# A change to a kernel

A Trainium2 kernel in raw Bass. Each change is traced through the code before it is run; then its result is given, and at the end why.

## The inputs

The reference program's inputs, by name, type and shape:

~~~text
x: float32 [4, 512, 512]
ctx_512: float32 [4, 512, 128]
L0_attn_Wq: float32 [512, 512]
L0_attn_Wk: float32 [512, 512]
L0_attn_Wv: float32 [512, 512]
L0_attn_Wo: float32 [512, 512]
L0_attn_gate: float32 [1, 16, 1, 1]
L0_xattn_Wq: float32 [128, 128]
L0_xattn_Wk: float32 [128, 128]
L0_xattn_gamma_raw: float32 []
L0_ffn_w_cls: float32 [64, 512]
L0_ffn_bias: float32 [64]
L0_ffn_w_gate_up: float32 [32, 512, 512]
L0_ffn_w_down: float32 [32, 256, 512]
L1_attn_w_q: float32 [512, 512]
L1_attn_w_k: float32 [512, 512]
L1_attn_w_v: float32 [512, 512]
L1_attn_w_o: float32 [512, 512]
L1_xattn_Wq: float32 [512, 512]
L1_xattn_Wkv_expand: float32 [1024, 128]
L1_xattn_Wout: float32 [512, 512]
L1_ffn_W1: float32 [2048, 512]
L1_ffn_W2: float32 [512, 2048]
L1_ffn_W3: float32 [2048, 512]
~~~

## The kernel

This version passes the check below. Parts that the changes do not touch are left out, as marked.

~~~python
from contextlib import ExitStack, contextmanager
from dataclasses import dataclass
import concourse.bass as bass
from concourse import mybir
ALU = mybir.AluOpType
ACT = mybir.ActivationFunctionType
AX = mybir.AxisListType
F32 = mybir.dt.float32
F32R = mybir.dt.float32r
BF16 = mybir.dt.bfloat16
I32 = mybir.dt.int32
U32 = mybir.dt.uint32
P = 128
B, S, D = 4, 512, 512
T = B * S
NT = S // P
NC = D // P
H, HD = 16, 32
HID = 2048
HC = P // HD
L = 128
# ... lines 22 to 48 left out
def constants(nc, env):
    with semaphores(nc) as take, ExitStack() as ctx:
# ... lines 51 to 69 stand in the diff
        def _(dve):
            dve.wait_ge(done, 6)
            dve.tensor_copy(env.ident_r[:], ident[:]).then_inc(copied, 1)
            dve.wait_ge(copied, 1)
def load_weights(nc, env, tag, jobs, also=None, pool_aside=None, dve_aside=None):
    stages = [(n, r) for n, (w, _, _) in enumerate(jobs) for r in range(w.shape[0] // 512)]
    with semaphores(nc) as take, ExitStack() as ctx:
        sem = lambda n: take(f"{tag}_{n}")
        raw = ctx.enter_context(nc.sbuf_tensor(f"{tag}_raw", [P, 2, NT, 512], F32))
        ps = ctx.enter_context(nc.psum_tensor(f"{tag}_ps", [P, 8, 512], F32))
        loaded = [sem(f"loaded{i}") for i in range(2)]
        turned, high_done, low_done, plain_done = sem("turned"), sem("high_done"), sem("low_done"), sem("plain_done")
        assert all(low is not None for _, _, low in jobs[:-1]) and jobs[-1][1].shape[1] <= 8
        block = ctx.enter_context(nc.Block())
        banks = []
# ... lines 85 to 128 left out
    def __init__(self, nc, sem, per, start=None):
        self.sem, self.per, self.start = sem, per, per if start is None else start
# ... lines 131 to 139 left out
def attention_layers(nc, env, tag, x_in, x_mid, x_out, wqT, wkT, wvT, woT, routed, ctx_in, cross_wq, cross_wkv, cross_wo, xs_all, got, w13T, w2_mixed, late_out):
    LAYERS = 2
    ALL = LAYERS * B
    G = ALL * NC
    QUAD, PAIRS, STACKS, KROWS = HC, 2 * NT, 3, 3 * HD
    with semaphores(nc) as take, ExitStack() as ctx:
        def sb(name, shape, dtype=F32):
            return ctx.enter_context(nc.sbuf_tensor(f"{tag}_{name}", shape, dtype))
        def sem(name):
            return take(f"{tag}_{name}")
# ... lines 150 to 242 left out
        probs = sb("probs", [P, 2, QUAD, S])
# ... lines 244 to 254 left out
        def place(*key):
            turn[key] = len(turn)
        STEPS = range(1 - NC, G + 2)
        UNITS = {(1, 1): ("o", 0), (1, 4): ("o", 1), (1, 6): ("x", 0), (2, 3): ("v", 0), (3, 3): ("v", 1)}
        def has(g):
            return 0 <= g < G
# ... lines 261 to 296 left out
        def banks(key, lo=0, hi=512):
            n = turn[key] % 3
            return ps[:, 2 * n:2 * n + 2, lo:hi]
        def bank(key, i, lo=0, hi=512, rows=P):
            return ps[0:rows, 2 * (turn[key] % 3) + i, lo:hi]
# ... lines 302 to 304 left out
        LAST = (ALL - 1, 1)
# ... lines 306 to 312 left out
        def free(key):
            return drained[turn[key] % 3]
        def wait_drained(eng, *key):
            eng.wait_ge(free(key), turn[key] // 3 + 1)
# ... lines 317 to 403 left out
            def claim(*key):
                if turn[key] >= 3:
                    pe.wait_ge(free(key), turn[key] // 3)
                return key
# ... lines 408 to 713 left out
        def _(pool):
# ... lines 715 to 726 left out
            for g in STEPS:
# ... lines 728 to 744 left out
                if g % NC == 0 and 1 <= g // NC + 1 < ALL:
# ... lines 746 to 752 stand in the diff
    with semaphores(nc) as take, ExitStack() as ctx:
        def sb(name, shape, dtype=F32):
            return ctx.enter_context(nc.sbuf_tensor(f"{tag}_{name}", shape, dtype))
        def sem(name):
            return take(f"{tag}_{name}")
        def pair(name, shape):
            return sb(f"{name}_hi", shape, F32R), sb(f"{name}_lo", shape, F32R)
        wqT, wkT, wvT, woT = pair("wq", [P, NC, D]), pair("wk", [P, NC, D]), pair("wv", [P, NC, D]), sb("wo", [P, NC, D])
# ... lines 761 to 796 left out
        part = sb("part", [P, 4, S], F32R)
        qk = sb("qk", [P, STACKS, 2, QUAD, S], F32R)
# ... lines 799 to 811 stand in the diff
        OUT_AT = {(0, PAIRS): 0, (1, 1): 1, (1, 3): 2, (1, 5): 3}
        VALUES_AT = {(2, 0): 0, (2, PAIRS): 1}
        def has(g):
            return 0 <= g < G
        def chunk(g):
            return CHUNKS[g % NC]
# ... lines 818 to 826 left out
        def linear_unit(g, s, first):
# ... lines 828 to 835 stand in the diff
# ... lines 836 to 840 left out
        def spare(m):
            return turn2 if m % 2 == 0 else turn1
# ... lines 843 to 848 stand in the diff
                    place("kq", g, s)
# ... lines 850 to 864 left out
            if g % 2 and has(g + 3):
                place("p", g + 3)
                place("p", g + 4)
            if out_unit(g, PAIRS):
# ... lines 869 to 874 stand in the diff
        def bank(key, i, lo=0, hi=512, rows=P):
            return ps[0:rows, 2 * (turn[key] % 3) + i, lo:hi]
        drained = [sem(f"drained{i}") for i in range(3)]
        stack_in, mx_in = [sem(f"stack_in{i}") for i in range(STACKS)], sem("mx_in")
        res_in, res_out, const_in = sem("res_in"), sem("res_out"), sem("const_in")
        ones_set, rows_set, gates = sem("ones_set"), sem("rows_set"), sem("gates")
        xT_ready, xT_hi, p_ready, v_ready = sem("xT_ready"), sem("xT_hi"), sem("p_ready"), sem("v_ready")
        mul1, rot1, mul2, mul3, rot2 = sem("mul1"), sem("rot1"), sem("mul2"), sem("mul3"), sem("rot2")
# ... lines 883 to 885 left out
# ... lines 886 to 891 stand in the diff
            eng.wait_ge(free(key), turn[key] // 3 + 1)
# ... lines 893 to 901 stand in the diff
# ... lines 902 to 914 left out
            for g in STEPS:
# ... lines 916 to 922 left out
                if c == 1 and b >= 1:
                    store(b - 1, 0)
# ... lines 925 to 930 stand in the diff
# ... lines 931 to 935 left out
        def _(pe):
            def claim(*key):
                if turn[key] >= 3:
                    pe.wait_ge(free(key), turn[key] // 3)
                return key
# ... lines 941 to 1036 left out
            def outputs(b, t):
                pe.wait_ge(o_done, NC * (b + 1))
                key = claim("o", b, t)
# ... lines 1040 to 1045 stand in the diff
                    if linear_unit(g, s, 3) is not None:
# ... lines 1047 to 1070 left out
                if out_unit(g, PAIRS):
# ... lines 1072 to 1077 stand in the diff
                t, w = s // 2, s % 2
# ... lines 1079 to 1084 stand in the diff
                src = turn1 if m % 2 == 0 else raw[1]
                act.wait_ge(rot1 if m % 2 == 0 else rot2, m // 2 + 1)
# ... lines 1087 to 1104 left out
            def maxima_rows(g):
                wait_drained(act, "mx", g)
# ... lines 1107 to 1115 stand in the diff
                for s in range(PAIRS):
# ... lines 1117 to 1151 left out
                    if turn_unit(g, s) is not None:
                        b = turn_unit(g, s)
# ... lines 1154 to 1159 stand in the diff
                    feature_exp(g + 3)
                if g % 2 and has(g + 3):
                    for i in range(2):
                        act.wait_ge(p_ready, g + 3 + i + 1)
# ... lines 1164 to 1169 stand in the diff
                t, w = s // 2, s % 2
# ... lines 1171 to 1174 left out
            def maxima_rows(g):
# ... lines 1176 to 1181 left out
                dve.tensor_tensor(mrow[:, 1, :], first, mrow[:, 0, :].bitcast(F32), ALU.subtract).then_inc(free(("mx", g)), 1)
            def reciprocals(g, t):
# ... lines 1184 to 1190 stand in the diff
                dve.tensor_tensor(turn1[:], raw[0][:], table(cosT, m), ALU.mult).then_inc(mul1, 1)
# ... lines 1192 to 1196 left out
            def feature(m):
                dve.wait_ge(feat_exp, m + 1)
                dve.wait_ge(feat_relu, m + 1)
# ... lines 1200 to 1206 stand in the diff
                dve.tensor_tensor(heads(spare(m)[:, 1, P:2 * P]), bank(("m", m), 1, P, P + HD).rearrange("p (o w) -> p o w", o=1).to_broadcast([P, HC, HD]), mask,
                                  ALU.mult).then_inc(free(("m", m)), 1)
# ... lines 1209 to 1215 left out
            def gate_shares():
# ... lines 1217 to 1219 left out
                for j in range(HC):
                    quarter = slice(j * HD, (j + 1) * HD)
                    dve.reciprocal(g_sig[quarter, :], gate_e[quarter, :].rearrange("p (c j) -> p j c", j=HC)[:, j, :]).then_inc(gates, 1)
                dve.wait_ge(gates, 2 + HC)
# ... lines 1224 to 1229 stand in the diff
                if g == STEPS[0] + 1:
                    gate_shares()
                for s in range(PAIRS):
# ... lines 1233 to 1236 left out
                    if g % 2 == 0 and has(g + 2):
# ... lines 1238 to 1241 left out
                        if s == 3:
# ... lines 1243 to 1248 stand in the diff
                        for t in (s - 5,) if s < 7 else (2, 3):
# ... lines 1250 to 1274 left out
        def _(pool):
            def low(m):
                pool.wait_ge(p_hi, m + 1)
                pool.tensor_tensor(part[:, 0:4:3, :], features(m)[:], part[:, 1:3, :].bitcast(F32), ALU.subtract).then_inc(p_lo, 1)
            def normalise(g):
                pool.wait_ge(rec_done, NT * (g + 1))
                pool.tensor_tensor(weighed[:, 0, :], weighed[:, 0, :], weighed[:, 1, :], ALU.mult).then_inc(norm_done, 1)
                pool.wait_ge(norm_done, g + 1)
                pool.wait_ge(l_done, g + 1)
                if g >= NC:
                    pool.wait_ge(y_ready, NT * (g // NC))
                pool.tensor_tensor(oT[:, chunk(g), :], weighed[:, 0, :], lin[:, g % LINS, :], ALU.add).then_inc(o_done, 1)
            def linear(m):
# ... lines 1288 to 1345 stand in the diff
        cin = shared_rows[:, 2].rearrange("p k (t l) -> p k t l", l=L)
        cT, qT, kT = sb("cT", [P, S]), sb("qT", [P, S]), sb("kT", [P, S])
        sim, adjacent = first_gu, sb("adjacent", [P, NT, S])
        signed = sb("signed", [P, 2, MOST, S])
        act_signs, dve_flags = sb("act_signs", [P, MOST, S], BF16), sb("dve_flags", [P, MOST, S], BF16)
        total, sign, offset, test, half, base = (sb(n, [P, 2, MOST]) for n in ("total", "sign", "offset", "test", "half", "base"))
        steps, powers = sb("steps", [P, 2, MOST, MANTISSA]), sb("powers", [P, MANTISSA])
        reached, spare, bound = sb("reached", [P, MOST]), sb("spare", [P, 3, MOST]), sb("bound", [P, MOST])
        work, top = sb("work", [P, 2, S]), sb("top", [P, NT, 8])
# ... lines 1355 to 1360 left out
        bias_sb = sb("bias", [P, E_ALL])
        iota_i, iota = sb("iota_i", [P, E_ALL], I32), sb("iota", [P, E_ALL])
        before, ones = sb("before", [P, P], BF16), sb("ones", [P, P], BF16)
# ... lines 1364 to 1370 left out
        mask = sb("mask", [P, NT, E_ROUTED], BF16)
        place = sb("place", [P, NT, E_ROUTED])
# ... lines 1373 to 1377 left out
        ps = ctx.enter_context(nc.psum_tensor(f"{tag}_ps", [P, 8, 512], F32))
# ... lines 1379 to 1389 left out
        counted_to, updated, scaled = ([sem(f"{n}{j}") for j in range(MOST)] for n in ("counted_to", "updated", "scaled"))
        pool_step, maxed, struck = sem("pool_step"), sem("maxed"), sem("struck")
        checked, bounds, tanh_done, masked, adj, adjT = (sem(n) for n in ("checked", "bounds", "tanh_done", "masked", "adj", "adjT"))
# ... lines 1393 to 1395 left out
        exp_done, route, counted, slots_done = (sem(n) for n in ("exp_done", "route", "counted", "slots_done"))
        scattered = [sem(f"scattered{i}") for i in range(2)]
        had_in, aside_in, aside_stored = sem("had_in"), [sem(f"aside_in{i}") for i in range(RAWS)], [sem(f"aside_stored{i}") for i in range(KEPT)]
        aside_ready, aside_kept = sem("aside_ready"), sem("aside_kept")
# ... lines 1400 to 1410 left out
        def asides(b):
            return range(sum(IN_BATCH[:b]), sum(IN_BATCH[:b + 1]) if b < B else ASIDES)
        def loads_until(i):
            return sum(1 for n in range(i) if n % KINDS != MIXED)
        def stores_until(i):
            return sum(1 for n in range(i) if n % KINDS != W2)
# ... lines 1417 to 1429 stand in the diff
            x_tiles, out_tiles, ctx_tiles = (ap.rearrange("(b t p) d -> b p t d", p=P, t=NT) for ap in (x_in, x_out, ctx_in))
            sp.dma_start(w_raw[:, 0, :], wq).then_inc(in_sem, 16)
# ... lines 1432 to 1498 left out
        def _(pe):
            def queries_keys(b):
# ... lines 1501 to 1508 stand in the diff
                pe.wait_ge(kept_qk, 3 * b + 1)
# ... lines 1510 to 1604 left out
        def _(act):
# ... lines 1606 to 1622 left out
            def count(b, r, j):
                i = b % 2
                if r == 0:
                    act.wait_ge(sim_copied, NT * b + j + 1)
                    if runs(j, b):
                        act.wait_ge(updated[j], runs(j, b) * sum(UPDATES))
                    src, against = sim[:, i, j, :], 0.0
                else:
                    act.wait_ge(updated[j], updates(j, b, r - 1))
                    src, against = signed[:, i, j, :], test[:, i, j:j + 1]
                if r == 1:
                    act.activation(src, sim[:, i, j, :], ACT.Copy, scale=sign[:, i, j:j + 1]).then_inc(scaled[j], 1)
                    act.wait_ge(scaled[j], runs(j, b) + 1)
                act.activation(act_signs[:, j, :], src, ACT.Sign, scale=-1.0, bias=against, accum_out=total[:, i, j:j + 1]).then_inc(counted_to[j], 1)
# ... lines 1637 to 1646 left out
            def keep_aside(n):
# ... lines 1648 to 1656 left out
                if kind == MIXED:
                    act.mul(aside_out[:, m % KEPT, :], src, HID ** -0.5).then_inc(aside_kept, 1)
# ... lines 1659 to 1667 stand in the diff
            act.wait_ge(prep_pe, 3)
            act.copy(wcT[:].rearrange("p c e -> p (c e)"), ps[:, 2, 0:NC * E_ALL]).then_inc(prep_act, 1)
# ... lines 1670 to 1672 left out
            for b in range(B):
                if b:
                    sigmoids(b - 1)
# ... lines 1676 to 1682 stand in the diff
                        keep_normed(b - 1)
# ... lines 1684 to 1702 left out
        def _(dve):
# ... lines 1704 to 1716 left out
            dve.tensor_scalar(gam[:, 2:3], gam[:, 1:2], 0.25, None, ALU.mult).then_inc(prep_dve, 1)
# ... lines 1718 to 1726 stand in the diff
                for r in range(lo, hi):
                    for t in tiles_here:
# ... lines 1729 to 1756 left out
            def blend_x(b):
# ... lines 1758 to 1767 left out
                for t in range(NT):
# ... lines 1769 to 1775 stand in the diff
                                      accum_out=reached[:, j:j + 1]).then_inc(checked, 1)
                dve.wait_ge(checked, at + n)
                dve.scalar_tensor_tensor(out=spare[:, 0, 0:n], in0=reached[:, 0:n], scalar=2.0, in1=offset[:, i, 0:n], op0=ALU.mult, op1=ALU.add
                                         ).then_inc(bounds, 1)
                dve.wait_ge(bounds, done + 1)
                dve.scalar_tensor_tensor(out=spare[:, 1, 0:n], in0=spare[:, 0, 0:n], scalar=S + 0.5, in1=steps[:, i, 0:n, MANTISSA - 1],
                                         op0=ALU.is_lt, op1=ALU.mult).then_inc(bounds, 1)
                dve.wait_ge(bounds, done + 2)
                dve.tensor_tensor(spare[:, 2, 0:n], test[:, i, 0:n], spare[:, 1, 0:n], ALU.subtract).then_inc(bounds, 1)
                dve.wait_ge(bounds, done + 3)
                dve.tensor_tensor(bound[:, 0:n], spare[:, 2, 0:n], sign[:, i, 0:n], ALU.mult).then_inc(bounds, 2)
                dve.wait_ge(bounds, done + 5)
# ... lines 1788 to 1794 stand in the diff
                    dve.scalar_tensor_tensor(out=adjacent[:, t, :], in0=adjacent[:, t, :], scalar=1.0, in1=sim[:, b % 2, t, :],
                                             op0=ALU.add, op1=ALU.mult).then_inc(adj, 1)
# ... lines 1797 to 1803 left out
            def normalize(b):
# ... lines 1805 to 1807 left out
                for t in range(NT):
# ... lines 1809 to 1815 stand in the diff
                    add_adjacency(b)
# ... lines 1817 to 1832 left out
                def step(ins, wait=True):
                    ins.then_inc(route, 1)
                    n[0] += 1
                    if wait:
                        dve.wait_ge(route, n[0])
# ... lines 1838 to 1912 left out
        def _(pool):
            n = [0]
            def step(ins):
                ins.then_inc(pool_step, 1)
                n[0] += 1
                pool.wait_ge(pool_step, n[0])
# ... lines 1919 to 1965 left out
            for b in range(B):
                sent = TESTS - LATE
                for r in range(TESTS):
                    for j in range(COUNTED[b]):
# ... lines 1970 to 1976 stand in the diff
# ... lines 1977 to 1987 left out
I_DIM = 256
def experts(nc, env, tag, slot_rows, out_rows, w_gate_up, w_down, w2T, w2_mixed, raw_gu, raw_d, shared_x, shared_rows):
    F = 2 * I_DIM // P
    G = I_DIM // P
    CT = CAP // P
    PAIRS = E_ROUTED // 2
    with semaphores(nc) as take, ExitStack() as ctx:
        def sb(name, shape, dtype=F32):
            return ctx.enter_context(nc.sbuf_tensor(f"{tag}_{name}", shape, dtype))
# ... lines 1997 to 2000 left out
        rows = sb("rows", [P, 2, CT, D])
# ... lines 2002 to 2156 left out
            def low(dst, src, hi, sig):
                dve.tensor_tensor(dst, src, hi.bitcast(F32), ALU.subtract).then_inc(sig.sem, 1)
# ... lines 2159 to 2212 left out
        def sb(name, shape, dtype=F32):
            return ctx.enter_context(nc.sbuf_tensor(f"{tag}_{name}", shape, dtype))
        def sem(name):
            return take(f"{tag}_{name}")
# ... lines 2217 to 2228 left out
        def place(*key):
            turn[key] = len(turn)
# ... lines 2231 to 2239 left out
        def chunk(k):
            return ff_chunk(first, slab, k)
        def bank(key, i):
            return ps[:, 2 * (turn[key] % 2) + i, :]
# ... lines 2244 to 2247 left out
        def free(key):
            return drained[turn[key] % 2]
# ... lines 2250 to 2294 left out
            def claim(*key):
                if turn[key] >= 2:
                    pe.wait_ge(free(key), turn[key] // 2)
                return key
# ... lines 2299 to 2435 left out
def decoder(nc, arg, out):
    env = Env()
    env.cos, env.sin = arg["cos"], arg["sin"]
    x = arg["x"].rearrange("b s d -> (b s) d")
    context = arg["ctx_512"].rearrange("b s d -> (b s) d")
    steps = [nc.dram_tensor(f"x_after_{n}", [T, D], F32).ap()
             for n in ("attn0", "graph", "experts", "attn1", "cross")]
    w13T = nc.dram_tensor("w13T", [HID, 2 * D], F32).ap()
    w2T, w2_mixed = nc.dram_tensor("w2T", [HID, D], F32).ap(), nc.dram_tensor("w2_mixed", [HID, D], F32).ap()
    slot_rows = nc.dram_tensor("slot_rows", [SLOTS, D], F32).ap()
# ... lines 2446 to 2455 stand in the diff
        with ExitStack() as moe:
            slots = moe.enter_context(nc.sbuf_tensor("slots", [P, B * NT * TOPK], I32))
            weights = moe.enter_context(nc.sbuf_tensor("weights", [P, B * NT * TOPK], F32))
            wqT, wkT, wvT = ([moe.enter_context(nc.sbuf_tensor(f"at_{n}_{part}", [P, NC, D], F32R)) for part in ("hi", "lo")] for n in ("wq", "wk", "wv"))
            woT = moe.enter_context(nc.sbuf_tensor("at_wo", [P, NC, D], F32))
            late_jobs = [(arg["L1_attn_w_q"], *wqT), (arg["L1_attn_w_k"], *wkT), (arg["L1_attn_w_v"], *wvT), (arg["L1_attn_w_o"], woT, None)]
            first = moe.enter_context(ExitStack())
            first_gu = first.enter_context(nc.sbuf_tensor("first_gu", [P, 2, NC, 2 * I_DIM], F32))
            first_d = first.enter_context(nc.sbuf_tensor("first_d", [P, 2, I_DIM // P, D], F32))
# ... lines 2465 to 2471 stand in the diff
                             arg["L1_xattn_Wkv_expand"], arg["L1_xattn_Wout"], shared_x, shared_rows, w13T, w2_mixed, late_out)
        network(nc, env, "ff", steps[4], out.rearrange("b s d -> (b s) d"), w13T, w2_mixed, shared_x, shared_rows, late_out)
# ... lines 2474 to 2488 left out
    arrays, arg = {}, {}
# ... lines 2490 to 2494 left out
        arg[name] = nc.dram_tensor(f"in_{name}_dram", a.shape, _mybir.dt.from_np(a.dtype), kind="ExternalInput").ap()
# ... lines 2496 to 2499 left out
~~~

## The check

Each version is built for the chip and then run in the instruction-level simulator with its race detector on. The run must end, and the outputs must be finite and agree with the reference within bounds. A version can fail by a data race, a semaphore race, a deadlock, NaN or inf, wrong values, a read of memory that it has not written, or a refusal by the build. The simulator fills memory that was never written with NaN and refuses most reads of bytes that still belong to an earlier tile. The race detector takes semaphore waits and drains, with what follows from them, as order. Queue order serves between TensorE's matmuls and transposes, except in the row-tile case below; on another engine it does not order a compute instruction's write after an earlier compute instruction's read, whatever the distance. It also counts as data races, when nothing orders them, two engines on one PSUM bank and 32-partition quadrant, reads included; two matmuls from different row tiles of one tiling mode into one bank and quadrant; and two Pool instructions in which different Q7 cores both read or both write the same 16 partitions, the cores being counted from each operand's start partition. A wait on an engine's compute instruction covers its earlier compute instructions. Most reads of SBUF or PSUM bytes last written under another tensor's name are refused, padding included.

## Change 1, to the kernel above

~~~diff
--- before.py
+++ after.py
@@ -51,19 +51,19 @@
         done = take("const_done")
         copied = take("const_copied")
         block = ctx.enter_context(nc.Block())
-        ident = env.ident
+        ident = ctx.enter_context(nc.sbuf_tensor("ident_raw", [P, P], F32))
         @block.gpsimd
         def _(pool):
             pool.memset(ident[:], 0.0).then_inc(done, 1)
             pool.memset(env.minus_half[:], -0.5).then_inc(done, 1)
             pool.memset(env.blockmask[:], 1.0).then_inc(done, 1)
             pool.wait_ge(done, 3)
-            mask = env.blockmask[:].rearrange("p (h w) -> p h w", w=HD + 1)
+            mask = env.blockmask[:]
             pool.affine_select(out=mask, in_=mask, compare_op=ALU.is_ge, fill=0.0, base=0,
-                               pattern=[[-HD, HC], [0, HD + 1]], channel_multiplier=1).then_inc(done, 1)
+                               pattern=[[-HD, HC]], channel_multiplier=1).then_inc(done, 1)
             pool.wait_ge(done, 4)
             pool.affine_select(out=mask, in_=mask, compare_op=ALU.is_ge, fill=0.0, base=HD - 1,
-                               pattern=[[HD, HC], [0, HD + 1]], channel_multiplier=-1).then_inc(done, 1)
+                               pattern=[[HD, HC]], channel_multiplier=-1).then_inc(done, 1)
             pool.affine_select(out=ident[:], in_=ident[:], compare_op=ALU.not_equal, fill=1.0, base=0,
                                pattern=[[-1, P]], channel_multiplier=1).then_inc(done, 1)
         @block.vector
@@ -746,7 +746,21 @@
                     rstds(g // NC + 1)
                 if g == G:
                     rstds(ALL)
-def attention_linear(nc, env, tag, x_in, x_out, wq, wk, wv, wo, gate):
+EXPONENT, MANTISSA = 8, 23
+TESTS = 1 + EXPONENT + MANTISSA
+UPDATES = [3] + [1] * (EXPONENT - 1) + [2] + [1] * MANTISSA
+GRAPH_HEADS = 4
+GRAPH_TOP = max(1, int(S * 0.3))
+GRAPH_SCALE = 1.0 / ((L // GRAPH_HEADS) ** 0.5 * GRAPH_HEADS)
+OFFSET = float(S + 1 - 2 * GRAPH_TOP)
+@dataclass
+class Search:
+    ctx_in: object
+    wq: object
+    wk: object
+    found: object
+    rows: object
+def attention_linear(nc, env, tag, x_in, x_out, wq, wk, wv, wo, gate, search):
     G = B * NC
     QUAD, PAIRS, STACKS, KROWS, LINS = HC, 2 * NT, 3, 3 * HD, 3
     CHUNKS = (0, 2, 1, 3)
@@ -799,13 +813,21 @@
         probs = sb("probs", [P, 2, QUAD, S])
         res = sb("res", [P, D])
         weighed = sb("weighed", [P, 2, S])
-        cosT, sinT = sb("cosT", [P, NC // 2, S]), sb("sinT", [P, NC // 2, S])
+        cosT, sinT = sb("cosT", [P, 1, S]), sb("sinT", [P, 1, S])
         raw = [sb(f"raw{i}", [P, 2, S]) for i in range(2)]
         turn1, turn2 = sb("turn1", [P, 2, S]), sb("turn2", [P, 2, S])
         lin = sb("lin", [P, LINS, S])
         gate_e, g_sig, g_not = sb("gate_e", [P, H]), sb("g_sig", [P, NC]), sb("g_not", [P, NC])
         ones = sb("ones", [P, HD])
         negmax, mrow = sb("negmax", [P, 2, NT * QUAD]), sb("mrow", [NT * QUAD, 2, P], F32R)
+        HALF = 2
+        signed, signs = sb("signed", [P, HALF, S]), sb("signs", [P, S], BF16)
+        small = sb("small", [P, 10, NT])
+        total, sign, offset, test, half_step, base, reached = (small[:, n] for n in range(7))
+        spare3, steps, powers = small[:, 7:10], sb("steps", [P, HALF, MANTISSA]), sb("powers", [P, MANTISSA])
+        scratch = probs[:].rearrange("p a b c -> p (a b c)")
+        graph_raw, graph_wT = scratch[:, 0:2 * L], scratch[:, 2 * L:4 * L]
+        graph_in, graph_cT, graph_qk, graph_kept = (scratch[:, n * S:(n + w) * S] for n, w in ((1, 1), (2, 1), (3, 2), (5, 2)))
         ps = ctx.enter_context(nc.psum_tensor(f"{tag}_ps", [P, 8, 512], F32))
         NUM, SUMS = 6, 7
         STEPS = range(1 - NC, G + 2)
@@ -828,8 +850,8 @@
             m = g + 1 + (s - first) // 3
             return m if g % 2 and s >= first and (s - first) % 3 == 0 and has(m) else None
         def table(which, m):
-            c = chunk(m)
-            return which[:, c:c + 1, :].to_broadcast([P, 2, S])
+            assert chunk(m) < NC // 2
+            return which[:, 0:1, :].to_broadcast([P, 2, S])
         def reciprocal_parts(g, s):
             if g % 2:
                 return (s - 2,) if 2 <= s < 2 + NT else ()
@@ -843,6 +865,19 @@
         turn = {}
         def place(*key):
             turn[key] = len(turn)
+        COUNTS = [[(r, HALF * h + j) for r in range(TESTS) for j in range(HALF)] for h in range(2)]
+        FIRST_AT = (-1, NC * 2)
+        CHECK_AT = ((7, 4), (G, 0))
+        def counts_at(g, s):
+            for h in range(2):
+                n = PAIRS * (g - FIRST_AT[h]) + s
+                if 0 <= n < len(COUNTS[h]):
+                    return [COUNTS[h][n]]
+            return []
+        def values_of(j):
+            return signed[:, j % HALF, :]
+        def updates(r):
+            return sum(UPDATES[:r + 1])
         for g in STEPS:
             for s in range(PAIRS):
                 if has(g):
@@ -869,6 +904,9 @@
                 place("o", *out_unit(g, PAIRS))
             if values_unit(g, PAIRS):
                 place("v", *values_unit(g, PAIRS))
+            if g == -2:
+                for n in range(4):
+                    place("g", n)
         def banks(key):
             n = turn[key] % 3
             return ps[:, 2 * n:2 * n + 2, :]
@@ -886,6 +924,10 @@
         qk_ready, kq_ready, mx_ready, mx_hi = sem("qk_ready"), sem("kq_ready"), sem("mx_ready"), sem("mx_hi")
         values_done, sums_done, values_out, sums_out = (sem(n) for n in ("values_done", "sums_done", "values_out", "sums_out"))
         rec_done, norm_done, o_done, y_ready = (sem(n) for n in ("rec_done", "norm_done", "o_done", "y_ready"))
+        search_in, graph_ready, kept, kept_out, kept_in = sem("search_in"), sem("graph_ready"), sem("graph_kept"), sem("kept_out"), sem("kept_in")
+        gate_in, counted = sem("gate_in"), sem("counted")
+        updated, scaled = ([sem(f"{n}{j}") for j in range(NT)] for n in ("updated", "scaled"))
+        powers_done, pool_step, checked, bounds = sem("powers_done"), sem("pool_step"), sem("checked"), sem("bounds")
         def free(key):
             return drained[turn[key] % 3]
         def wait_drained(eng, *key):
@@ -893,9 +935,18 @@
         block = ctx.enter_context(nc.Block())
         @block.sync
         def _(sp):
-            for dst, src in ((cosT, env.cos), (sinT, env.sin)):
-                sp.dma_start(dst[:], src.rearrange("(c p) s -> p c s", p=P)).then_inc(const_in, 16)
-            sp.dma_start(gate_e[:], gate.rearrange("a h b c -> (a b c h)").partition_broadcast(P)).then_inc(const_in, 16)
+            def load_tables(m):
+                if m:
+                    sp.wait_ge(const_in, 32 * (m // 2))
+                    sp.wait_ge(mul2, m // 2)
+                    sp.wait_ge(mul3, m // 2)
+                for dst, src in ((cosT, env.cos), (sinT, env.sin)):
+                    sp.dma_start(dst[:, 0, :], src[chunk(m) * P:(chunk(m) + 1) * P, :]).then_inc(const_in, 16)
+            load_tables(0)
+            sp.dma_start(gate_e[:], gate.rearrange("a h b c -> (a b c h)").partition_broadcast(P)).then_inc(gate_in, 16)
+            sp.dma_start(graph_raw[:, 0:L], search.wq).then_inc(search_in, 16)
+            sp.dma_start(graph_raw[:, L:2 * L], search.wk).then_inc(search_in, 16)
+            sp.dma_start(graph_in.rearrange("p (t l) -> p t l", l=L), search.ctx_in.rearrange("(b t p) d -> b p t d", p=P, t=NT)[0]).then_inc(search_in, 16)
             def stack(g):
                 sp.wait_ge(p_lo, g + 1)
                 if g >= STACKS:
@@ -925,6 +976,15 @@
                     load_residual(b - 1, 1)
                 if has(g + 2):
                     stack(g + 2)
+                if g == -1:
+                    sp.wait_ge(kept, 1)
+                    sp.dma_start(search.rows, graph_kept.rearrange("p (t s) -> p t s", t=HALF)).then_inc(kept_out, 16)
+                if g == FIRST_AT[1] - 1:
+                    sp.wait_ge(kept_out, 16)
+                    sp.wait_ge(checked, HALF)
+                    sp.dma_start(signed[:], search.rows).then_inc(kept_in, 16)
+                if g % 2 and g + 3 and has(g + 3):
+                    load_tables(g + 3)
                 if c == 1 and b >= 1:
                     store(b - 1, 1)
                     load_residual(b - 1, 2)
@@ -1040,6 +1100,26 @@
                 for dc in range(NC):
                     mm = pe.matmul(bank(key, 0), oT[:, dc, t * P:(t + 1) * P], woT[:, dc, :], start=dc == 0, stop=dc == NC - 1, skip_group_check=True)
                 mm.then_inc(y_ready, 1)
+            def turn_graph():
+                pe.wait_ge(search_in, 48)
+                claim("g", 0)
+                for n in range(2):
+                    pe.transpose(bank(("g", 0), 0, n * L, (n + 1) * L), graph_raw[:, n * L:(n + 1) * L], env.ident[:])
+                for t in range(NT):
+                    mm = pe.transpose(bank(("g", 0), 1, t * P, (t + 1) * P), graph_in[:, t * L:(t + 1) * L], env.ident[:])
+                mm.then_inc(graph_ready, 1)
+                wait_drained(pe, "g", 0)
+                claim("g", 1)
+                for n in range(2):
+                    mm = pe.matmul(bank(("g", 1), n), graph_wT[:, n * L:(n + 1) * L], graph_cT, start=True, stop=True)
+                mm.then_inc(graph_ready, 1)
+                wait_drained(pe, "g", 1)
+                for u in range(2):
+                    key = claim("g", 2 + u)
+                    for i in range(2):
+                        t = 2 * u + i
+                        mm = pe.matmul(bank(key, i), graph_qk[:, t * P:(t + 1) * P], graph_qk[:, S:2 * S], start=True, stop=True)
+                    mm.then_inc(graph_ready, 1)
             pe.wait_ge(ones_set, 1)
             for g in STEPS:
                 for s in range(PAIRS):
@@ -1072,6 +1152,8 @@
                     outputs(*out_unit(g, PAIRS))
                 if values_unit(g, PAIRS):
                     values(*values_unit(g, PAIRS))
+                if g == -2:
+                    turn_graph()
         @block.scalar
         def _(act):
             def exponentials(g, s):
@@ -1079,6 +1161,8 @@
                 act.wait_ge(kq_ready, PAIRS * g + s + 1)
                 if NT * g + t >= 2:
                     act.wait_ge(sums_done, NT * g + t - 1)
+                if NT * g + t == 0:
+                    act.wait_ge(kept_out, 16)
                 act.activation(probs[:, t % 2, 2 * w:2 * w + 2, :], banks(("kq", g, s)), ACT.Exp, scale=SCALE
                                ).then_inc(free(("kq", g, s)), 1)
             def high(m):
@@ -1107,9 +1191,37 @@
                 for r in range(2):
                     act.dma_start(qk[KROWS + r:KROWS + r + 1, g % STACKS, 0].rearrange("o j (t k) -> o (j t) k", k=P).bitcast(F32),
                                   mrow[:, r, :].bitcast(F32)).then_inc(mx_in, 16)
+            def keep_graph():
+                act.wait_ge(graph_ready, 1)
+                act.copy(graph_wT, bank(("g", 0), 0, 0, 2 * L))
+                act.copy(graph_cT, bank(("g", 0), 1)).then_inc(free(("g", 0)), 1)
+                act.wait_ge(graph_ready, 2)
+                act.copy(graph_qk.rearrange("p (n s) -> p n s", n=2), banks(("g", 1))).then_inc(free(("g", 1)), 1)
+                act.wait_ge(graph_ready, 3)
+                act.copy(signed[:], banks(("g", 2))).then_inc(free(("g", 2)), 1)
+                act.wait_ge(graph_ready, 4)
+                act.copy(graph_kept.rearrange("p (t s) -> p t s", t=HALF), banks(("g", 3))).then_inc(free(("g", 3)), 1)
+                act.sem_inc(kept, 1)
+            def count(r, j):
+                n = j // HALF * len(COUNTS[0]) + COUNTS[j // HALF].index((r, j))
+                if n:
+                    act.wait_ge(counted, n)
+                if r == 0:
+                    if j < HALF:
+                        wait_drained(act, "g", 2)
+                    else:
+                        act.wait_ge(kept_in, 16)
+                    against = 0.0
+                else:
+                    act.wait_ge(updated[j], updates(r - 1))
+                    against = test[:, j:j + 1]
+                if r == 1:
+                    act.activation(values_of(j), values_of(j), ACT.Copy, scale=sign[:, j:j + 1]).then_inc(scaled[j], 1)
+                    act.wait_ge(scaled[j], 1)
+                act.activation(signs[:], values_of(j), ACT.Sign, scale=-1.0, bias=against, accum_out=total[:, j:j + 1]).then_inc(counted, 1)
             for g in STEPS:
                 if g == STEPS[0] + 1:
-                    act.wait_ge(const_in, 16 * 3)
+                    act.wait_ge(gate_in, 16)
                     act.activation(gate_e[:], gate_e[:], ACT.Exp, scale=-1.0).then_inc(gates, 1)
                 if g == -1:
                     act.wait_ge(gates, 2 + 2 * HC)
@@ -1154,6 +1266,8 @@
                         for i in range(2):
                             act.wait_ge(xT_ready, 2 * b + i + 1)
                             act.copy(xnT[0][:, 2 * i:2 * i + 2, :], banks(("xT", b, i))).then_inc(xT_hi, 1)
+                    for r, j in counts_at(g, s):
+                        count(r, j)
                 if has(g + 1):
                     maxima_rows(g + 1)
                 if g % 2 == 0 and has(g + 3):
@@ -1164,6 +1278,8 @@
                         act.copy(raw[i][:], banks(("p", g + 3 + i))).then_inc(free(("p", g + 3 + i)), 1)
                 if values_unit(g, PAIRS):
                     values_copy(*values_unit(g, PAIRS))
+                if g == -2:
+                    keep_graph()
         @block.vector
         def _(dve):
             def maxima(g, s):
@@ -1184,7 +1300,7 @@
                 dve.wait_ge(sums_out, g + 1)
                 dve.reciprocal(weighed[:, 1, t * P:(t + 1) * P], weighed[:, 1, t * P:(t + 1) * P]).then_inc(rec_done, 1)
             def rotate_first(m):
-                dve.wait_ge(const_in, 16 * 3)
+                dve.wait_ge(const_in, 32 * (m // 2 + 1))
                 wait_drained(dve, "p", m + 1)
                 if m >= 1:
                     dve.wait_ge(l_done, m)
@@ -1200,7 +1316,7 @@
                 dve.scalar_tensor_tensor(out=features(m)[:], in0=raw[0][:], scalar=1.0, in1=features(m)[:],
                                          op0=ALU.min, op1=ALU.add).then_inc(feat_done, 1)
             def memory_out(m):
-                mask = env.blockmask[:].rearrange("p (h w) -> p h w", w=HD + 1)[:, :, 0:HD]
+                mask = env.blockmask[:].rearrange("p (h w) -> p h w", w=1).to_broadcast([P, HC, HD])
                 dve.wait_ge(mem_ready, m + 1)
                 heads = lambda ap: ap.rearrange("p (h w) -> p h w", w=HD)
                 dve.tensor_tensor(heads(spare(m)[:, 1, 0:P]), heads(bank(("m", m), 1, 0, P)), mask, ALU.mult).then_inc(mem_done, 1)
@@ -1224,6 +1340,23 @@
                 for j in range(HC):
                     quarter = slice(j * HD, (j + 1) * HD)
                     dve.tensor_scalar(g_not[quarter, :], g_sig[quarter, :], -1.0, 1.0, ALU.mult, ALU.add).then_inc(gates, 1)
+            def exact_bounds(h):
+                here = slice(HALF * h, HALF * (h + 1))
+                dve.wait_ge(counted, len(COUNTS[0]) * (h + 1))
+                for j in range(HALF * h, HALF * (h + 1)):
+                    dve.wait_ge(updated[j], updates(TESTS - 1))
+                    if h or j:
+                        dve.wait_ge(checked, j)
+                    dve.tensor_scalar(signs[:], values_of(j), test[:, j:j + 1], 0.0, ALU.is_ge, ALU.add, accum_out=reached[:, j:j + 1]).then_inc(checked, 1)
+                dve.wait_ge(checked, HALF * (h + 1))
+                dve.scalar_tensor_tensor(out=spare3[:, 0, here], in0=reached[:, here], scalar=2.0, in1=offset[:, here], op0=ALU.mult, op1=ALU.add).then_inc(bounds, 1)
+                dve.wait_ge(bounds, 4 * h + 1)
+                dve.scalar_tensor_tensor(out=spare3[:, 1, here], in0=spare3[:, 0, here], scalar=S + 0.5, in1=steps[:, :, MANTISSA - 1],
+                                         op0=ALU.is_lt, op1=ALU.mult).then_inc(bounds, 1)
+                dve.wait_ge(bounds, 4 * h + 2)
+                dve.tensor_tensor(spare3[:, 2, here], test[:, here], spare3[:, 1, here], ALU.subtract).then_inc(bounds, 1)
+                dve.wait_ge(bounds, 4 * h + 3)
+                dve.tensor_tensor(search.found[:, here], spare3[:, 2, here], sign[:, here], ALU.mult).then_inc(bounds, 1)
             dve.memset(ones[:], 1.0).then_inc(ones_set, 1)
             for g in STEPS:
                 b, c = g // NC, g % NC
@@ -1243,6 +1376,9 @@
                             rotate_third(g + 2)
                     if g % 2 and has(g + 2) and s == 3:
                         feature(g + 2)
+                    for h in range(2):
+                        if CHECK_AT[h] == (g, s):
+                            exact_bounds(h)
                     for t in reciprocal_parts(g, s) if has(g - 1) else ():
                         reciprocals(g - 1, t)
                     if g % 2 and has(g + 1) and s >= 5:
@@ -1288,58 +1424,101 @@
                 pool.wait_ge(l_out, m + 1)
                 pool.wait_ge(l_rec, NT * (m + 1))
                 pool.tensor_tensor(lin[:, m % LINS, :], lin[:, m % LINS, :], spare(m)[:, 0, :], ALU.mult).then_inc(l_done, 1)
+            waited = [0]
+            def step(ins):
+                ins.then_inc(pool_step, 1)
+                waited[0] += 1
+                pool.wait_ge(pool_step, waited[0])
+            def update(r, j):
+                pool.wait_ge(counted, j // HALF * len(COUNTS[0]) + COUNTS[j // HALF].index((r, j)) + 1)
+                a, sg, off, c, h, e = (x[:, j:j + 1] for x in (total, sign, offset, test, half_step, base))
+                if r == 0:
+                    step(pool.tensor_scalar(h, a, OFFSET - 0.5, 0.5, ALU.is_lt, ALU.subtract))
+                    pool.tensor_scalar(sg, h, 2.0, None, ALU.mult).then_inc(updated[j], 1)
+                    pool.tensor_scalar(off, h, 2.0 * OFFSET, None, ALU.mult).then_inc(updated[j], 1)
+                    pool.memset(c, 2.0).then_inc(updated[j], 1)
+                elif r < EXPONENT:
+                    up = 2.0 ** (1 << (EXPONENT - 1 - r))
+                    step(pool.tensor_scalar(h, a, off, up - 1.0 / up, ALU.is_lt, ALU.mult))
+                    pool.tensor_scalar(c, h, 1.0 / up, c, ALU.add, ALU.mult).then_inc(updated[j], 1)
+                elif r == EXPONENT:
+                    step(pool.tensor_scalar(h, a, off, 0.5, ALU.is_lt, ALU.mult))
+                    step(pool.tensor_scalar(e, h, 0.5, c, ALU.add, ALU.mult))
+                    pool.tensor_scalar(c, e, 1.5, None, ALU.mult).then_inc(updated[j], 1)
+                    pool.tensor_scalar(steps[:, j % HALF, :], powers[:], e, None, ALU.mult).then_inc(updated[j], 1)
+                else:
+                    k, last = r - EXPONENT - 1, r == TESTS - 1
+                    step(pool.tensor_scalar(h, a, off, 1.0 if last else 0.5, ALU.is_lt, ALU.mult if last else ALU.subtract))
+                    pool.tensor_scalar(c, h, steps[:, j % HALF, k:k + 1], c, ALU.mult, ALU.add).then_inc(updated[j], 1)
+            def updates_for(g, lo, hi):
+                for s in range(lo, hi):
+                    for r, j in counts_at(g, s):
+                        update(r, j)
+            for k in range(MANTISSA):
+                pool.memset(powers[:, k:k + 1], 2.0 ** -(k + 1)).then_inc(powers_done, 1)
+            pool.wait_ge(powers_done, MANTISSA)
             pool.memset(qk[KROWS:KROWS + 2, :, 1].bitcast(F32), 1.0).then_inc(rows_set, 1)
             pool.wait_ge(rows_set, 1)
             for g in STEPS:
                 b, c = g // NC, g % NC
-                if g % 2 == 0 and has(g + 2):
-                    pool.wait_ge(mul1, g + 4)
-                    pool.tensor_tensor(turn1[:], turn1[:], turn2[:], ALU.subtract).then_inc(rot1, 1)
-                    pool.tensor_tensor(raw[1][:], raw[1][:], table(cosT, g + 2), ALU.mult).then_inc(mul3, 1)
-                    low(g + 2)
-                    pool.wait_ge(mul2, g // 2 + 2)
-                    pool.wait_ge(mul3, g // 2 + 2)
-                    pool.tensor_tensor(raw[1][:], raw[1][:], turn2[:], ALU.add).then_inc(rot2, 1)
-                if g % 2 and has(g + 2):
-                    low(g + 2)
-                if has(g - 1):
-                    normalise(g - 1)
-                if g % 2 and has(g + 1):
-                    linear(g + 1)
-                    linear(g + 2)
+                if g % 2 == 0:
+                    updates_for(g, 0, 2)
+                    if has(g + 2):
+                        pool.wait_ge(mul1, g + 4)
+                        pool.tensor_tensor(turn1[:], turn1[:], turn2[:], ALU.subtract).then_inc(rot1, 1)
+                    updates_for(g, 2, 3)
+                    if has(g + 2):
+                        pool.tensor_tensor(raw[1][:], raw[1][:], table(cosT, g + 2), ALU.mult).then_inc(mul3, 1)
+                    updates_for(g, 3, 4)
+                    if has(g + 2):
+                        low(g + 2)
+                    updates_for(g, 4, 5)
+                    if has(g + 2):
+                        pool.wait_ge(mul2, g // 2 + 2)
+                        pool.wait_ge(mul3, g // 2 + 2)
+                        pool.tensor_tensor(raw[1][:], raw[1][:], turn2[:], ALU.add).then_inc(rot2, 1)
+                    updates_for(g, 5, PAIRS)
+                    if has(g - 1):
+                        normalise(g - 1)
+                else:
+                    updates_for(g, 0, 1)
+                    if has(g + 2):
+                        low(g + 2)
+                    updates_for(g, 1, 6)
+                    if has(g - 1):
+                        normalise(g - 1)
+                    updates_for(g, 6, PAIRS)
+                    if has(g + 1):
+                        linear(g + 1)
+                        linear(g + 2)
                 if c == 0 and 1 <= b + 1 < B:
                     rstds(pool, b + 1)
 def alloc_consts(nc, env, ctx):
     def sb(name, shape, dtype=F32):
         return ctx.enter_context(nc.sbuf_tensor(name, shape, dtype))
-    env.ident, env.ident_r = sb("ident", [P, P]), sb("ident_r", [P, P], F32R)
+    env.ident_r = sb("ident_r", [P, P], F32R)
+    env.ident = env.ident_r[:].bitcast(F32)
     env.minus_half = sb("minus_half", [P, NT])
 E_ROUTED, E_ALL, TOPK = 32, 64, 8
 CAP = 256
 SLOTS = E_ROUTED * CAP
 W_SCALE, W_EPS = 1.5, 1e-20
-GRAPH_HEADS = 4
-GRAPH_TOP = max(1, int(S * 0.3))
-GRAPH_SCALE = 1.0 / ((L // GRAPH_HEADS) ** 0.5 * GRAPH_HEADS)
-def graph_and_router(nc, env, tag, x_in, x_out, ctx_in, wq, wk, gamma, w_cls, bias, slot_rows, none_row, slots, weights, w1, w3, w2, hadamard, w13T, w2T, late_jobs, first_gu, first_d, shared_x, shared_rows, w_gate_up, w_down):
+def graph_and_router(nc, env, tag, x_in, x_out, ctx_in, wq, wk, gamma, w_cls, bias, slot_rows, none_row, slots, weights, w1, w3, w2, hadamard, w13T, w2T, late_jobs, first_gu, first_d, shared_x, shared_rows, w_gate_up, w_down, found):
     with semaphores(nc) as take, ExitStack() as ctx:
         def sb(name, shape, dtype=F32):
             return ctx.enter_context(nc.sbuf_tensor(f"{tag}_{name}", shape, dtype))
         def sem(name):
             return take(f"{tag}_{name}")
-        COUNTED = (2, 2, 2, 2)
+        READY, COUNTED = (NT, 0, 0, 0), (0, 2, 2, 2)
         MOST = max(COUNTED)
-        EXPONENT, MANTISSA = 8, 23
-        TESTS = 1 + EXPONENT + MANTISSA
-        OFFSET = float(S + 1 - 2 * GRAPH_TOP)
         ROUNDS = (GRAPH_TOP - 1) // 8
         LAST = GRAPH_TOP - 1 - 8 * ROUNDS
         MASK, ROUTE_STEPS = 11, 39
         CHUNKS, KINDS = HID // P, 4
         W1, W3, W2, MIXED = range(KINDS)
         ASIDES = CHUNKS * KINDS
-        IN_BATCH = (14, 12, 12, 18)
-        ROUND_ASIDES = 12
+        IN_BATCH = (0, 18, 18, 20)
+        ROUND_ASIDES = 18
         RAWS, KEPT = 4, 3
         wqT, wkT, wcT = sb("wqT", [P, L]), sb("wkT", [P, L]), sb("wcT", [P, NC, E_ALL])
         w_raw, wc_raw = sb("w_raw", [P, 2, L]), sb("wc_raw", [E_ALL, D])
@@ -1417,13 +1596,14 @@
         loaded_kinds = [n for n in range(ASIDES) if n % KINDS != MIXED]
         def runs(j, b):
             return sum(1 for n in COUNTED[:b] if j < n)
-        UPDATES = [3] + [1] * (EXPONENT - 1) + [2] + [1] * MANTISSA
+        def struck_tiles(b):
+            return range(READY[b] + COUNTED[b], NT)
         def updates(j, b, r):
             return runs(j, b) * sum(UPDATES) + sum(UPDATES[:r + 1])
         def rounds_done(b, r):
-            return sum((NT - n) * (ROUNDS + 1) for n in COUNTED[:b]) + (NT - COUNTED[b]) * r
+            return sum(len(struck_tiles(n)) * (ROUNDS + 1) for n in range(b)) + len(struck_tiles(b)) * r
         def strikes_done(b, r):
-            return sum((NT - n) * ROUNDS for n in COUNTED[:b]) + (NT - COUNTED[b]) * r
+            return sum(len(struck_tiles(n)) * ROUNDS for n in range(b)) + len(struck_tiles(b)) * r
         block = ctx.enter_context(nc.Block())
         @block.sync
         def _(sp):
@@ -1501,8 +1681,8 @@
                 pe.wait_ge(ctx_loaded[b % 2], 16 * (b // 2 + 1))
                 if b:
                     pe.wait_ge(sim_copied, NT * b)
-                if b >= 2:
-                    pe.wait_ge(aside_kept, len(asides(b - 2)) + asides(b - 2).start)
+                if b > 2:
+                    pe.wait_ge(aside_kept, asides(b - 2).stop)
                 for t in range(NT):
                     mm = pe.transpose(ps[:, 0, t * P:(t + 1) * P], cin[:, b % 2, t, :], env.ident[:])
                 mm.then_inc(turned, 1)
@@ -1659,9 +1839,8 @@
                 else:
                     act.copy(aside_out[:, m % KEPT, :], src).then_inc(aside_kept, 1)
             def aside_of(b, r):
-                first = 18 if b else 4
-                i = r - first if b else (r - first) // 2 if (r - first) % 2 == 0 else -1
-                return asides(b)[i] if 0 <= i < (ROUND_ASIDES if b else len(asides(b))) else None
+                i = r - (TESTS - ROUND_ASIDES)
+                return asides(b)[i] if b and i >= 0 else None
             for n, w in enumerate((wqT, wkT)):
                 act.wait_ge(prep_pe, n + 1)
                 act.copy(w[:], ps[:, n, 0:P]).then_inc(prep_act, 1)
@@ -1676,7 +1855,7 @@
                 for r in range(TESTS):
                     for j in range(COUNTED[b]):
                         count(b, r, j)
-                    if r == (4 if b else 2) and b + 1 < B:
+                    if r == (4 if b else 0) and b + 1 < B:
                         keep_queries_keys(b + 1)
                         keep_similarities(b + 1)
                     if b and r == 9:
@@ -1718,9 +1897,9 @@
             dve.tensor_scalar(gam[:, 3:4], gam[:, 1:2], -1.0, 1.0, ALU.mult, ALU.add).then_inc(prep_dve, 1)
             dve.wait_ge(prep_dve, 7)
             def strike_out(b, lo, hi):
-                if b >= B:
+                if b >= B or not struck_tiles(b):
                     return
-                tiles_here = range(COUNTED[b], NT)
+                tiles_here = struck_tiles(b)
                 if lo == 0:
                     dve.wait_ge(sim_copied, NT * (b + 1))
                     carry()
@@ -1769,7 +1948,7 @@
                     dve.tensor_scalar(xo[:, t, :], xs[:, t, :], blend[:, 2, t:t + 1], blend[:, 1, t:t + 1], ALU.mult, ALU.add).then_inc(blended[0], 1)
             def exact_bounds(b):
                 n, i = COUNTED[b], b % 2
-                at, done = sum(COUNTED[:b]), 5 * b
+                at, done = sum(COUNTED[:b]), 5 * (b - 1)
                 for j in range(n):
                     dve.wait_ge(updated[j], updates(j, b, TESTS - 1))
                     dve.tensor_scalar(dve_flags[:, j, :], signed[:, i, j, :], test[:, i, j:j + 1], 0.0, ALU.is_ge, ALU.add,
@@ -1788,7 +1967,7 @@
             def adjacency(b):
                 for t in range(NT):
                     dve.wait_ge(tanh_done, NT * b + t + 1)
-                    least = bound[:, t:t + 1] if t < COUNTED[b] else top[:, t, LAST:LAST + 1]
+                    least = found[:, t:t + 1] if t < READY[b] else bound[:, t:t + 1] if t < COUNTED[b] else top[:, t, LAST:LAST + 1]
                     dve.tensor_scalar(sim[:, b % 2, t, :], sim[:, b % 2, t, :], least, gam[:, 2:3], ALU.is_ge, ALU.mult).then_inc(masked, 1)
                 for t in range(NT):
                     dve.wait_ge(masked, NT * b + t + 1)
@@ -1809,7 +1988,8 @@
                     dve.tensor_scalar(xn[:, b % 2, t, :], xo[:, t, :], mv[:, 1, t, 0:1], rstd[:, 1, t, 0:1],
                                       ALU.subtract, ALU.mult).then_inc(xn_done, 1)
             def finish(b):
-                exact_bounds(b)
+                if COUNTED[b]:
+                    exact_bounds(b)
                 adjacency(b)
                 strike_out(b + 1, 0, 2)
                 if b < B - 1:
@@ -1970,7 +2150,7 @@
                         update(b, r, j)
                     if b and r == 4:
                         rstds(b - 1, 1)
-                    if r == (26 if b else 24):
+                    if r == (26 if b else 0):
                         rstds(b, 0)
                     if b >= 2 and r in EARLY:
                         scatter(b - 2, sent, sent + EARLY[r])
@@ -2446,10 +2626,12 @@
     out_rows = nc.dram_tensor("out_rows", [SLOTS + 1, D], F32).ap()
     with ExitStack() as ctx:
         alloc_consts(nc, env, ctx)
-        with nc.sbuf_tensor("blockmask", [P, HC * (HD + 1)], F32) as env.blockmask:
+        search_rows = nc.dram_tensor("search_rows", [P, 2, S], F32).ap()
+        found = ctx.enter_context(nc.sbuf_tensor("found", [P, NT], F32))
+        with nc.sbuf_tensor("blockmask", [P, HC], F32) as env.blockmask:
             constants(nc, env)
             attention_linear(nc, env, "a0", x, steps[0], arg["L0_attn_Wq"], arg["L0_attn_Wk"], arg["L0_attn_Wv"], arg["L0_attn_Wo"],
-                             arg["L0_attn_gate"])
+                             arg["L0_attn_gate"], Search(context, arg["L0_xattn_Wq"], arg["L0_xattn_Wk"], found, search_rows))
         shared_x = ctx.enter_context(nc.sbuf_tensor("shared_x", [P, 2, NT, D], F32))
         shared_rows = ctx.enter_context(nc.sbuf_tensor("shared_rows", [P, 3, 2, D], F32))
         late_out = ctx.enter_context(semaphores(nc))("late_out")
@@ -2465,7 +2647,7 @@
             graph_and_router(nc, env, "gr", steps[0], steps[1], context, arg["L0_xattn_Wq"], arg["L0_xattn_Wk"],
                              arg["L0_xattn_gamma_raw"], arg["L0_ffn_w_cls"], arg["L0_ffn_bias"], slot_rows,
                              out_rows[SLOTS:SLOTS + 1, :], slots, weights, arg["L1_ffn_W1"], arg["L1_ffn_W3"], arg["L1_ffn_W2"],
-                             arg["hadamard"], w13T, w2T, late_jobs, first_gu, first_d, shared_x, shared_rows, arg["L0_ffn_w_gate_up"], arg["L0_ffn_w_down"])
+                             arg["hadamard"], w13T, w2T, late_jobs, first_gu, first_d, shared_x, shared_rows, arg["L0_ffn_w_gate_up"], arg["L0_ffn_w_down"], found)
             experts(nc, env, "ex", slot_rows, out_rows[0:SLOTS, :], arg["L0_ffn_w_gate_up"], arg["L0_ffn_w_down"], w2T, w2_mixed, first_gu, first_d, shared_x, shared_rows)
             first.close()
             attention_layers(nc, env, "at", steps[1], steps[3], steps[4], wqT, wkT, wvT, woT, Routed(steps[2], out_rows, slots, weights), context, arg["L1_xattn_Wq"],
~~~

### Trace

1. Hunks in order.
- constants: `ident` becomes a local `ident_raw`; `blockmask` shrinks to [P, HC].
- New constants, `Search`, and a `search` argument.
- `cosT`/`sinT` become [P,1,S]; `signed`, `signs`, `small`, `steps`, `powers` are new; `scratch` views `probs`.
- `table`, `COUNTS`, `FIRST_AT`, `CHECK_AT`, four PSUM turns `("g", n)`, new semaphores.
- SP: `load_tables`, `gate_in`, search loads, `kept_out`, `kept_in`.
- PE `turn_graph`; ACT `keep_graph` and `count`; DVE `exact_bounds`; Pool `update` interleaved.
- `env.ident` becomes a bitcast of `ident_r`.
- Graph stage: `READY`, `COUNTED`, `IN_BATCH`, `aside_of`, `struck_tiles`, `found`.
- decoder: `search_rows`, `found`.

2. Constants. `done` counts three memsets, two mask selects and one ident select, which is 6, and DVE waits `done, 6`. The second mask select follows `wait_ge(done, 4)`. For partition p and column h the mask keeps 32h <= p <= 32h+31, the old block. `memory_out` broadcasts one column over HD, giving [P,4,32]. `ident_r` holds exact 0 and 1, so the F32 bitcast reads a true identity, written under its own name. Nothing fails here.

3. Are the single-chunk tables overwritten under a reader? `load_tables(0)` gives `const_in` 32. At g=-1, m=2: SP waits `const_in` 32, `mul2` 1, `mul3` 1. `mul3` is Pool's read of `cosT`. `mul2` is a DVE increment, one per rotation. Pool waits `mul1, g + 4`, which is m+2, so two `mul1` per rotation; the turn1 one is printed and reads `cosT`. The lines after `rotate_first`'s first product are left out, but the name order and Pool's wait put `mul2` last on DVE, covering the earlier ones. `rotate_first(2)` waits 64. At the last load, g=11, m=14: waits 224, 7, 7, and the reader waits 256. `chunk` of even m is 0 or 1, so the assertion holds. Pool's `table` read follows a DVE instruction that had waited for the load.

4. Scratch inside `probs`: 4096 elements. raw 0:256, wT 256:512, in 512:1024, cT 1024:1536, qk 1536:2560, kept 2560:3584; disjoint and inside. PE waits `search_in` 48 for three DMAs. ACT copies wT and cT and increments the drained semaphore on the second; PE waits it before the matmuls. `graph_ready` runs 1, 2, 3, 4. Is scratch overwritten early? `exponentials` at `NT * g + t == 0` waits `kept_out, 16`, and ACT has already waited `graph_ready, 4`, so PE's reads are finished too.

5. PSUM turns. `place("g", n)` is at the end of g=-2, where PE also calls `turn_graph` and ACT `keep_graph`. Four consecutive turns take slots a, b, c, a; `claim` of g3 waits for g0's drain. g2 and g3 need no later ACT work. No cycle within these printed lines.

6. `act.sem_inc(kept, 1)` stands alone after the copy to `graph_kept`. The Trainium skill's PSUM page says an increment on a sequencer instruction may fire while the engine's previous work is in flight. So does SP read `graph_kept` unordered? At g=-1 SP runs `stack(g + 2)` first: `sp.wait_ge(p_lo, g + 1)` with argument 1 means `p_lo` 2. Pool's second `low`, `low(1)`, is at its step -1, after `updates_for(g, 0, 1)`, whose `update` waits `counted` 1. That increment is on ACT's Sign in step -1, issued after the `graph_kept` copy. A wait on that instruction covers the copy, and Pool's `p_lo` carries it to SP. The read is ordered by this chain even if the lone increment is early.

7. Counting, first half. n = 8(g+1)+s, 64 entries, g=-1 to 6. Round 0 waits the drain of g2 before reading `signed`. Round 1 waits `updated[j]` 3, and the three last instructions of r=0 supply it. It rewrites `signed` after `counted` n, so the earlier read is done, and `scaled` orders the next read. `total` is rewritten only after `updated`, hence after Pool's read. Pool's `h` is rewritten after `counted`, which follows ACT's wait on `updated`. The sum of updates is 3+7+2+23 = 35, the value DVE awaits.

8. Second half. At g=7 SP waits `kept_out` 16 and `checked` 2, then loads `signed`; `checked` follows DVE's `counted` 64, so ACT's reads are done. ACT at (8,0) waits `kept_in`, and through it its write to `signs` follows DVE's writes. `steps` columns are reused: Pool writes them at r=8, n=16, g=10. DVE's read of `steps` in `exact_bounds(0)` comes after `checked`, so does anything order it? Pool's `normalise(7)` at g=8 waits `rec_done` 32, raised by DVE in step 8, after (7,4). Ordered. `bounds` waits 1,2,3 then 5,6,7 match four increments per half.

9. Deadlock among ACT, Pool and DVE. Count at slot s needs the update of slot s-2. Even g: updates 0 and 1 come before `rot1`, 2 before `mul3`, 3 before `low`, 4 after it. So count 6 needs `low(g+2)`, hence ACT's `high(g+2)` by slot 6. Odd g: count 3 needs update 1, after `low(g+2)`, so `high(g+2)` must come by slot 3 ahead of the count; DVE's `feature` is at s == 3. The ACT slot of `high` is in left-out lines. The split of updates at 0 and 1 on odd steps and 3 and 4 on even ones fits such slots, but this is not proved. `normalise(g-1)` needs DVE reciprocals of the same step: on even g all eight updates are before it; on odd g updates 6 and 7 stand behind it, and counts 0 and 1 of the next step, where it has counts, need them.

10. `exact_bounds(1)` at (16,0): counts end at g=15, updates at Pool step 15, so the wait is met. `found` gets all four columns.

11. Graph stage. `IN_BATCH` sums to 56 as before (14+12+12+18). `aside_of` gives i = r-14, 0 to 17; batch 3 leaves two of 20 over, where the old split left six. `queries_keys(3)` waits 18; for b=2 the old wait would be on 0. `runs(j,1)` is 0, `done` is 5(b-1)=0 and `at` 0 for b=1. b=0 strikes nothing and takes `found`. Its DVE reads of `sim` still follow `tanh_done`. The threshold is compared with `sim`; the left-out copy of `sim` must be unscaled for the values to agree.

12. Space in the linear stage: saved 4096 (tables), 512 (ident), 512 (mask); added 4096+1024+160+184+92+16 = 5572, net about 452 bytes. The total cannot be formed. The new Pool ops are SBUF tensor_scalar and memset forms; GpSimd touches no PSUM.

13. Weighing. The riskiest new access is SP's read of `graph_kept`, closed by `pool.wait_ge(counted, ...)` through `p_lo`. What stays open is the unseen slot of `high` against the odd-step counts, with a possible hang, and less so space and values. No printed line shows a failure, so the forecast is a pass, with a hang the next candidate.

Verdict before the run: it passes the check (chance of passing: 69 in 100).

### Result

The version passed the check.

## Why change 1 passed

A near version failed with a data race:

~~~text
RaceCondition: Single-core race (core 0)
WRITE(a0_signs) without proper synchronization with prior op WRITE(a0_signs) which is Activation instruction #472, but this WRITE is only synchronized with Activation instructions through #470.
Prior Instruction I-4484 : ACT Activation wait:S[a0_updated3]>=34 out=[dt.bfloat16@a0_signs_set:[[512, 128], [1, 512]], dt.float32@a0_small_set+3:[[40, 128], [1, 1]]] in=[dt.float32@a0_signed_set+512:[[1024, 128], [1, 512]], dt.float32@a0_small_set+15:[[40, 128], [1, 1]], -1, 0] func=ActivationFunctionType.Sign  update:S[a0_counted]++1
[cut]
~~~

From that version to this one:

~~~diff
--- before.py
+++ after.py
@@ -1343,4 +1343,5 @@
             def exact_bounds(h):
                 here = slice(HALF * h, HALF * (h + 1))
+                dve.wait_ge(counted, len(COUNTS[0]) * (h + 1))
                 for j in range(HALF * h, HALF * (h + 1)):
                     dve.wait_ge(updated[j], updates(TESTS - 1))
~~~

The weak place is `signs`, one [P, S] scratch tile that ACT's `count` and DVE's `exact_bounds` both write. Each `update` of tile j waits only for that tile's own count. For h=1, `updated[2]` reaching 35 rests on Pool's wait for `counted` 64 + 62 + 1 = 127. The last count, (31, 3), is number 128 and also writes `signs`. DVE awaits `updated[3]` only on the next trip of its loop, after its first write.

The line `dve.wait_ge(counted, len(COUNTS[0]) * (h + 1))` asks for 64, then 128, before either tile is checked, so the half's last Sign is complete.

The near version lacks exactly this line. Its message names the Sign waiting `a0_updated3` >= 34, which is `updates(30)`, with `total` column 3: count (31, 3). The later write was ordered only through Activation #470, not #472. The message does not name that write; by elimination it is DVE's `tensor_scalar` for j=2 at (16, 0), since the only other write of `signs` after that Sign, for j=3, waits for `updated[3]` 35 and so for count (31, 3). Half 0 was not the one reported; likely left-out waits before (7, 4) cover it.

The deciding rule, that two engines' writes to the same bytes need semaphore order, comes from the check and the message. No printed line reads `signs`, so the overlap should not alter results on a chip (not run).

The trace in hindsight. The forecast was right, but no step names the ordering the near version lost. Step 8 is nearest: it uses "DVE's `counted` 64" to protect ACT's reads of `signed`, and orders `signs` only in the direction from DVE to ACT. Step 10 takes (16, 0) as a question of whether the wait is met, without saying that 128 there orders DVE's first `signs` write after count (31, 3). Steps 3 (order of `mul2`), 9 (slot of `high`) and 11 (unscaled `sim`) rested on left-out lines. The pass settles the hang, space and value doubts for the simulator.

To carry over. When two engines dump unwanted elementwise output into one shared scratch tile, check that the second engine's wait covers the first engine's last write to that tile, not only the last result it consumes for one index.
